# A change to a kernel

A Trainium2 kernel in raw Bass. Each change is traced through the code before it is run; then its result is given, and at the end why.

## The inputs

From the reference program:

~~~python
kernel_name = 'mk_conv_preact_d4_conv_nhwc16_r4_50ad56'
~~~

The reference program's inputs, by name, type and shape:

~~~text
x: float32 [4, 128, 128, 16]
L0_conv_h0: float32 [16, 16, 1, 1]
L0_conv_numerators: float32 [4, 16, 16, 8, 8]
L0_conv_denumerator: float32 [16, 16, 8, 8]
L1_conv_Wq: float32 [8, 8, 16, 4096]
L1_conv_bq: float32 [4096]
L1_conv_Wk: float32 [8, 8, 16, 4096]
L1_conv_bk: float32 [4096]
L1_conv_Wv: float32 [8, 8, 16, 4096]
L1_conv_bv: float32 [4096]
L1_conv_ln_scale: float32 [16]
L1_conv_ln_bias: float32 [16]
L1_conv_Wout: float32 [8, 8, 64, 1024]
L1_conv_bout: float32 [1024]
L2_conv_filters: float32 [3, 3, 16, 16]
L2_conv_bias: float32 [16]
L3_conv_h0: float32 [16, 16, 1, 1]
L3_conv_numerators: float32 [4, 16, 16, 8, 8]
L3_conv_denumerator: float32 [16, 16, 8, 8]
~~~

## The kernel

This version passes the check below. Parts that the changes do not touch are left out, as marked.

~~~python
from contextlib import ExitStack
import numpy as np
import concourse.bass as bass
from concourse import mybir
ALU = mybir.AluOpType
ACT = mybir.ActivationFunctionType
AX = mybir.AxisListType
F32 = mybir.dt.float32
def allocators(nc, ctx, prefix):
    sems = []
    def clear():
        nc.clear_and_free_semaphores(sems)
        nc.all_engine_barrier()
    ctx.callback(clear)
    def sb(name, shape, dt=F32):
        return ctx.enter_context(nc.sbuf_tensor(prefix + name, shape, dt))
    def ps(name, shape):
        return ctx.enter_context(nc.psum_tensor(prefix + name, shape, F32))
    def sem(name):
        sems.append(nc.alloc_semaphore(name=prefix + name))
        return sems[-1]
    return sb, ps, sem
L, FW, B, C = 128, 64, 4, 16
LAGS = 4
ROW = L + LAGS
def dft_tables():
# ... lines 27 to 30 left out
    q = np.tile(np.arange(1, 9), 8).astype(f64)
# ... lines 32 to 67 left out
def patch_tables():
    f64 = np.float64
    u, v = np.repeat(np.arange(8), 8), np.tile(np.arange(8), 8)
# ... lines 71 to 90 left out
GROUPS = L // 4
def split_high(eng, out, src):
    return eng.activation(out, src, ACT.Copy)
def split_low(eng, out, src, high):
    return eng.tensor_tensor(out, src, high.bitcast(F32), ALU.subtract)
def split_product(pe, out, w, x, first, last):
    pe.matmul(out, w[0], x[0], start=first, stop=False)
    pe.matmul(out, w[0], x[1], start=False, stop=False)
    return pe.matmul(out, w[1], x[0], start=False, stop=last)
def build_filters(nc, io, scratch, const):
    QUARTERS, PAIRS = 8, 64
    BLOCKS = [list(range(4 * n, 4 * n + 4)) for n in range(15)] + [[60, 61], [62, 63], [FW]]
    NB = len(BLOCKS)
    KB, PIECES = L // 8, 8
    with ExitStack() as ctx:
# ... lines 106 to 139 left out
        def table_load(eng, blk):
            fws = BLOCKS[blk]
            eng.dma_start(table[:, blk % 2, 0:len(fws)],
                          const["taps"][:, fws[0] * 2 * L:(fws[-1] + 1) * 2 * L]).then_inc(table_in[blk % 2], 16)
        @block.sync
        def _(sp):
            for layer in range(2):
                for ab_ in range(2):
                    src = io[("den", "num")[ab_] + str(layer)].rearrange("(t a) b p q -> t (a b) (p q)", t=2)
                    for t in range(2):
                        sp.dma_start(raw[:, layer * 4 + ab_ * 2 + t, :], src[t]).then_inc(raw_in, 16)
            sp.dma_start(ident[:], const["ident"]).then_inc(raw_in, 16)
            sp.dma_start(inv_h[:], const["inv_h"]).then_inc(consts_in, 16)
# ... lines 153 to 161 left out
            def store(q, jp, piece):
                if piece == 0:
                    for k in range(2):
                        sp.wait_ge(far_out[k], q * KB + 9 + 8 * jp)
                at = slice(GROUPS // PIECES * piece, GROUPS // PIECES * (piece + 1))
                sp.dma_start(scratch["filters"][at, :, q, jp].rearrange("g p n -> p g n"),
                             stage[:, jp, at].rearrange("p g m s k -> p g (m s k)")).then_inc(stored[jp], 16)
            def step(q):
                for blk in range(NB):
                    sp.wait_ge(ab_ready, q * NB + blk - 1)
                    table_load(sp, blk)
                    if 2 <= blk < 10 and not (isinstance(q, int) and q == 1):
                        store(q - 2, 1, blk - 2)
                    if blk >= 10:
                        store(q - 1, 0, blk - 10)
# ... lines 177 to 184 left out
        def transform_taps(q, blk):
            n = q * NB + blk
            nc.tensor.wait_ge(table_in[blk % 2], 16 * (q * (NB // 2) + blk // 2 + 1))
            if not (isinstance(q, int) and n < 2):
                nc.tensor.wait_ge(prod_ready, n - 1)
            for k in range(len(BLOCKS[blk])):
                for part in range(2):
                    mm = nc.tensor.matmul(ab[blk % 2][:, k, part], table[:, blk % 2, k, part],
                                          taps_ab[:, q], start=True, stop=True)
            mm.then_inc(ab_ready, 1)
        LAG_GROUPS, SLOT_UNITS = [range(0)] * NB, [range(0)] * NB
        for n in range(4):
# ... lines 197 to 201 left out
        def lag_tile(half, g):
            return lags[:, half, g // 4 % 2, :, 4 * (g % 4):4 * (g % 4) + 4, :].rearrange("p k i l -> p i k l")
        def to_lags(q, k, g):
# ... lines 205 to 207 left out
            for m in range(4):
# ... lines 209 to 214 left out
                mm = nc.tensor.matmul(hi, re, inv_h[:, 1], start=False, stop=True)
            mm.then_inc(mid_ready, 1)
        def to_slots(q, u):
            kb = u % KB
            if kb == 0:
                nc.tensor.wait_ge(lags_low, q * 16 + u // 2 + 8)
            nc.tensor.wait_ge(far_out[u % 2], q * KB + u // 2 + 1)
            for j in range(2):
                mm = split_product(nc.tensor, far[u % 2][:, :, j], [lags[:, m, j, 2 * (KB - 1 - kb):2 * (KB - kb)].rearrange("p k i l -> p (k i l)") for m in range(2)],
                                   [respread[:, m] for m in range(2)], True, True)
            mm.then_inc(far_ready, 1)
        @block.tensor
        def _(pe):
# ... lines 228 to 234 left out
            def turn_back(q, k, blk):
                if blk == 1:
                    pe.wait_ge(spec_ready, q + 1)
                for g in LAG_GROUPS[blk]:
                    to_lags(q, k, g)
                for u in SLOT_UNITS[blk]:
                    to_slots(q, u)
            def step(q, k):
                for blk in range(NB):
                    transform_taps(q + 1, blk)
                    turn_back(q, k, blk)
# ... lines 246 to 257 left out
            def split_den(q, blk):
                n, f, s = q * NB + blk, len(BLOCKS[blk]), blk % 2
                act.wait_ge(ab_ready, n + 1)
                if not (isinstance(q, int) and n < 2):
                    act.wait_ge(prod_ready, n - 1)
                    act.wait_ge(mag_ready, n - 1)
                nc.scalar.activation(den[:, s, 0:f], ab[s][:, 0:f, :, 0], ACT.Copy)
                nc.scalar.activation(sq[:, s, 0:f], ab[s][:, 0:f, :, 0], ACT.Square).then_inc(den_ready, 1)
            def lags_out(q, g):
                if g % 8 == 0 and not (isinstance(q, int) and q == 0 and g == 0):
                    act.wait_ge(far_ready, q * 2 * KB + 2 * g)
                act.wait_ge(mid_ready, q * 16 + g + 1)
                split_high(nc.scalar, lag_tile(0, g), mid[g % 2][:].rearrange("p i (k l) -> p i k l", l=LAGS)).then_inc(lags_high, 1)
            def slots_out(q, u):
                jp, kb = u // KB, u % KB
                act.wait_ge(far_ready, q * 2 * KB + u + 1)
                if kb == 0 and not (isinstance(q, int) and q == 0):
                    act.wait_ge(stored[jp], 16 * PIECES * q)
                nc.scalar.activation(stage[:, jp, :, :, :, kb], far[u % 2][:].rearrange("p g j (c s) -> p g (j c) s", c=2),
                                     ACT.Copy).then_inc(far_out[u % 2], 1)
            for k in range(2):
                act.sem_inc(far_out[k], 1)
            def step(q):
                for blk in range(NB):
                    split_den(q + 1, blk)
                    for g in LAG_GROUPS[blk]:
                        lags_out(q, g)
                    for u in SLOT_UNITS[blk]:
                        slots_out(q, u)
# ... lines 287 to 299 left out
        def _(dve):
# ... lines 301 to 319 left out
            for layer in range(2):
                at = slice(4 * layer, 4 * layer + 4)
                nc.vector.tensor_tensor(taps_ab[:, at, 1], taps_ab[:, at, 1], h0_taps[:, at], ALU.add).then_inc(taps_ready, 1)
            dve.wait_ge(respread_split, 1)
            split_low(nc.vector, respread[:, 1], respread_raw[:], respread[:, 0]).then_inc(respread_split, 1)
            def quotient(q, blk):
                n, f, s = q * NB + blk, len(BLOCKS[blk]), blk % 2
                dve.wait_ge(den_ready, n + 1)
                if not (isinstance(q, int) and n < 2):
                    dve.wait_ge(quot_ready, n - 1)
                nc.vector.tensor_tensor(straight[:, s, 0:f], ab[s][:, 0:f, :, 1], den[:, s, 0:f], ALU.mult)
                nc.vector.tensor_tensor(crossed[:, s, 0:f, 0], ab[s][:, 0:f, 1, 1], den[:, s, 0:f, 0], ALU.mult)
                nc.vector.tensor_tensor(crossed[:, s, 0:f, 1], ab[s][:, 0:f, 0, 1], den[:, s, 0:f, 1],
                                        ALU.mult).then_inc(prod_ready, 1)
                dve.wait_ge(mag_ready, n + 1)
                nc.vector.reciprocal(rec[:, s, 0:f], mag[:, s, 0:f]).then_inc(rec_ready, 1)
            def lags_rest(q, g):
                dve.wait_ge(lags_high, q * 16 + g + 1)
                split_low(nc.vector, lag_tile(1, g), mid[g % 2][:].rearrange("p i (k l) -> p i k l", l=LAGS), lag_tile(0, g)).then_inc(lags_low, 1)
            def step(q):
                for blk in range(NB):
                    quotient(q + 1, blk)
                    for g in LAG_GROUPS[blk]:
                        lags_rest(q, g)
# ... lines 344 to 351 left out
        def _(pool):
            def magnitude(q, blk):
                n, f, s = q * NB + blk, len(BLOCKS[blk]), blk % 2
                pool.wait_ge(den_ready, n + 1)
                if not (isinstance(q, int) and n < 2):
                    pool.wait_ge(rec_ready, n - 1)
                nc.gpsimd.tensor_tensor(mag[:, s, 0:f], sq[:, s, 0:f, 0], sq[:, s, 0:f, 1], ALU.add).then_inc(mag_ready, 1)
            def combine(q, k):
                magnitude(q, 0)
# ... lines 361 to 380 left out
                nc.gpsimd.tensor_tensor(spec[:, k, 0, :, 0], spec[:, k, 0, :, 0], nyq[:, 1], ALU.subtract)
                nc.gpsimd.tensor_tensor(spec[:, k, 1, :, 0], spec[:, k, 1, :, 0], nyq[:, 0], ALU.add).then_inc(spec_ready, 1)
            combine(0, 0)
            combine(1, 1)
# ... lines 385 to 387 left out
def spectrum(nc, image, source, scratch, const, tag):
    with ExitStack() as ctx:
# ... lines 390 to 404 left out
        freq = [ps(f"freq{k}", [128, B, L]) for k in range(2)]
# ... lines 406 to 430 left out
        def _(dve):
# ... lines 432 to 440 left out
            dve.wait_ge(sum_ready, 1)
            nc.vector.tensor_reduce(mean[:], tot[:].rearrange("p (n s) -> p n s", s=2), AX.X, ALU.add).then_inc(mean_ready, 1)
            dve.wait_ge(mean_ready, 1)
            nc.vector.tensor_tensor(dev[:], sample[:, :, :, 1], mean[:].unsqueeze(2).broadcast_to([128, 32, 2]),
# ... lines 445 to 448 left out
            nc.vector.scalar_tensor_tensor(out=spread[:], in0=sample[:, :, :, 2], scalar=1.0 / 128, in1=dev[:],
                                           op0=ALU.mult, op1=ALU.add).then_inc(spread_ready, 1)
            dve.wait_ge(sum_ready, 2)
            nc.vector.tensor_reduce(var[:], tot[:].rearrange("p (n s) -> p n s", s=2), AX.X, ALU.add).then_inc(var_ready, 1)
            dve.wait_ge(std_ready, 1)
            nc.vector.reciprocal(rstd[:], std[:]).then_inc(rstd_ready, 1)
# ... lines 455 to 463 left out
        def _(act):
            act.wait_ge(var_ready, 1)
            act.wait_ge(zeroed, 1)
            nc.scalar.activation(std[:], var[:], ACT.Sqrt, bias=eps[:, 0:1]).then_inc(std_ready, 1)
            for u in range(2 * C):
                act.wait_ge(freq_ready, u + 1)
                if u >= 4:
                    act.wait_ge(stored[u % 4], 32 * (u // 4))
                nc.scalar.activation(rows[:, u % 4, :, LAGS:ROW], freq[u % 2][:], ACT.Copy).then_inc(rows_ready, 1)
        @block.tensor
        def _(pe):
            def turn_channel(i):
                if i >= 4:
                    pe.wait_ge(cols_ready, i - 3)
                for b in range(B):
                    mm = nc.tensor.transpose(turn[i % 4][:, b], image[:, b, :, i], ident[:])
                mm.then_inc(turn_ready, 1)
            pe.wait_ge(consts_in, 48)
            if source is not None:
# ... lines 483 to 487 left out
            nc.tensor.matmul(tot[:].rearrange("p (n s) -> p n s", s=2), average[:],
                             stats[:].rearrange("p n (s k) -> p n s k", k=3)[:, :, :, 1], start=True, stop=True).then_inc(sum_ready, 1)
            pe.wait_ge(mean_ready, 1)
            pe.wait_ge(spread_ready, 1)
            nc.tensor.matmul(tot[:], average[:], spread[:].rearrange("p n s -> p (n s)"), start=True, stop=True).then_inc(sum_ready, 1)
            for i in range(C):
                pe.wait_ge(cols_ready, i + 1)
                for par in range(2):
                    u = 2 * i + par
                    if u >= 2:
                        pe.wait_ge(rows_ready, u - 1)
                    nc.tensor.matmul(freq[par][:], fwd_w[:, par], cols[:, i], start=True, stop=True).then_inc(freq_ready, 1)
                if i + 4 < C:
                    turn_channel(i + 4)
def convolve(nc, layer, scratch, tag):
    KB, RING, HALVES = L // 8, 4, 2
    RUN = 4 * B * ROW - LAGS
    with ExitStack() as ctx:
# ... lines 506 to 516 left out
        def load(eng, g, k):
            eng.dma_start(filt[0:64, k].rearrange("p h j c n -> p h (j c n)"),
                          scratch["filters"][bass.ds(g, 1), :, 4 * layer:4 * layer + 4].rearrange("o (h p) q j n -> p (o h) (q j n)", h=HALVES)
                          ).then_inc(filt_in[k], 16)
            at = scratch["spectrum"].rearrange("c i s n -> (c i) (s n)")[:, bass.ds(4 * B * ROW * g, 4 * B * ROW)]
            eng.dma_start(shifted[:, k].rearrange("p s b h -> p (s b h)")[:, 0:RUN],
                          bass.AP(tensor=at.tensor, offset=at.offset + 1, ap=[[L * B * ROW, 2 * C], [1, LAGS], [1, RUN]])).then_inc(rows_in[k], 16)
        def block_of(k, lower, column, first):
            return filt[64 * lower:64 * lower + 64, k, :, :, column, KB * first:4 * KB].rearrange("p h j n -> p (h j) n")
        @block.sync
        def _(sp):
            for k in range(RING):
                load(sp, k, k)
            with sp.Fori(1, GROUPS // RING) as n:
                for k in range(RING):
                    sp.wait_ge(group_done, RING * (n - 1) + k + 1)
                    load(sp, RING * n + k, k)
        @block.tensor
        def _(pe):
            def groups(n):
                for k in range(RING):
# ... lines 538 to 545 left out
                    for kb in range(KB):
                        for h in (1, 0):
                            lag = 8 * kb + LAGS * (HALVES - 1 - h)
                            for s in range(4):
                                mm = nc.tensor.matmul(
                                    acc[k][32 * s:32 * s + 32, :, lag:L],
                                    filt[:, k, h, :, :, KB * s + kb].rearrange("p j c -> p (j c)"),
                                    shifted[:, k, s, :, 0:L - lag], start=lag == 0, stop=lag == L - LAGS)
                    mm.then_inc(group_done, 1)
            groups(0)
            with pe.Fori(1, GROUPS // RING) as n:
                groups(n)
        @block.vector
        def _(dve):
            def copy(n, k):
                dve.wait_ge(filt_in[k], 16 * (n + 1))
                first = isinstance(n, int) and n == 0 and k == 0
                nc.vector.tensor_copy(block_of(k, 1, 1, first), block_of(k, 0, 0, first)).then_inc(copied, 1)
            def drain(n, k):
                dve.wait_ge(group_done, RING * n + k + 1)
                if not isinstance(n, int):
                    dve.wait_ge(stored[k], 16 * n)
                nc.vector.tensor_copy(out[:, k], acc[k][:]).then_inc(acc_out[k], 1)
            def dc_and_nyquist():
                dve.wait_ge(filt_in[0], 16)
                nc.vector.tensor_copy(filt[64:128, 0, :, :, 1, 0:KB], filt[0:64, 0, :, :, 1, 0:KB]).then_inc(cleared, 1)
                nc.vector.memset(filt[64:128, 0, :, :, 0, 0:KB], 0.0)
                dve.wait_ge(cleared, 1)
                nc.vector.memset(filt[0:64, 0, :, :, 1, 0:KB], 0.0).then_inc(cleared, 1)
# ... lines 575 to 588 left out
        def _(act):
            def negate(n, k):
                act.wait_ge(filt_in[k], 16 * (n + 1))
                first = isinstance(n, int) and n == 0 and k == 0
                nc.scalar.activation(block_of(k, 1, 0, first), block_of(k, 0, 1, first), ACT.Copy, scale=-1.0).then_inc(negated, 1)
            def store(n, k):
                act.wait_ge(acc_out[k], n + 1)
                act.dma_start(scratch["products"][bass.ds(4 * (RING * n + k), 4)].rearrange("s j c n -> (s j c) n"),
                              out[:, k].rearrange("p b h -> p (b h)")).then_inc(stored[k], 16)
# ... lines 598 to 609 left out
def back_to_image(nc, image, out_dram, scratch, const, tag):
    QUARTERS = 4
    UNITS = [(quarter, b) for quarter in range(QUARTERS) for b in range(B)]
    with ExitStack() as ctx:
# ... lines 614 to 621 left out
        def _(sp):
            sp.dma_start(inv_w[:], const["inv_w"]).then_inc(consts_in, 16)
            for quarter in range(QUARTERS):
                for par in range(2):
                    for c in range(2):
                        sp.dma_start(prod[FW * c:FW * (c + 1), quarter, par].rearrange("p j b h -> p j (b h)"),
                                     scratch["products"][FW * par:FW * (par + 1), 4 * quarter:4 * quarter + 4, c]).then_inc(prod_in[quarter], 16)
        @block.tensor
        def _(pe):
            pe.wait_ge(consts_in, 16)
            for u, (quarter, b) in enumerate(UNITS):
                if b == 0:
                    pe.wait_ge(prod_in[quarter], 16 * 4)
                if u >= 4:
                    pe.wait_ge(added, u - 3)
                for j in range(4):
                    for par in range(2):
                        mm = nc.tensor.matmul(img[u % 4][:, j], prod[:, quarter, par, j, b], inv_w[:, par],
                                              start=par == 0, stop=par == 1)
                mm.then_inc(done, 1)
        @block.vector
        def _(dve):
            for u, (quarter, b) in enumerate(UNITS):
                dve.wait_ge(done, u + 1)
                at = image[:, b, :, 4 * quarter:4 * quarter + 4]
                nc.vector.tensor_tensor(at, at, img[u % 4][:].rearrange("p j w -> p w j"), ALU.add).then_inc(added, 1)
        @block.scalar
        def _(act):
            if out_dram is not None:
                for b in range(B):
                    act.wait_ge(added, 4 * (QUARTERS - 1) + b + 1)
                    act.dma_start(out_dram[b], image[:, b]).then_inc(out_stored, 16)
                act.wait_ge(out_stored, 16 * B)
PATCHES = 1024
N = 512
def slabs(w):
    return w.rearrange("r s c (d n) -> d (s c) r n", d=8)
def moments_tensors(sb, ps):
    return (sb("average", [128, 128]), sb("eps", [128, 1]), sb("stats", [128, B, 8, 6]), sb("dev", [128, B, 16]),
            sb("spread", [128, B, 16]), sb("var", [128, B]), sb("std", [128, B]), ps("tot", [128, B, 16]))
def to_patches(nc, io, image, mean, rstd, raw, scratch, const, tag):
    with ExitStack() as ctx:
# ... lines 664 to 674 left out
        def _(sp):
            sp.dma_start(ident[:], const["ident"]).then_inc(ident_in, 16)
            sp.dma_start(average[:], const["average_groups"]).then_inc(average_in, 16)
            sp.dma_start(raw[:, 0], slabs(io["Wq"])[0]).then_inc(next_in, 16)
            for half in range(2):
                sp.wait_ge(moved, 8 * half + 8)
                sp.dma_start(scratch["patches"][half], xt[:, :, N * half:N * half + N]).then_inc(stored, 16)
            sp.wait_ge(stored, 32)
            sp.wait_ge(next_in, 16)
        @block.tensor
        def _(pe):
            pe.wait_ge(ident_in, 16)
            for t in range(16):
                if t >= 4:
                    pe.wait_ge(moved, t - 3)
                for k in range(4):
                    b, ww = (4 * t + k) // 16, (4 * t + k) % 16
                    mm = nc.tensor.transpose(turn[t % 4][:, k], image[:, b, 8 * ww:8 * ww + 8, :].rearrange("h s c -> h (s c)"),
                                             ident[:])
                mm.then_inc(turned, 1)
            pe.wait_ge(average_in, 16)
            pe.wait_ge(stats_ready, 8 * B)
            nc.tensor.matmul(tot[:], average[:], sample[:, :, :, 1], start=True, stop=True).then_inc(sum_ready, 1)
            pe.wait_ge(step, 5)
            nc.tensor.matmul(tot[:], average[:], spread[:], start=True, stop=True).then_inc(sum_ready, 1)
        @block.scalar
        def _(act):
            for t in range(16):
                act.wait_ge(turned, t + 1)
                nc.scalar.activation(xt[:, :, 64 * t:64 * t + 64], turn[t % 4][:].rearrange("p k (h r) -> p r (k h)", r=8),
                                     ACT.Copy).then_inc(moved, 1)
            act.wait_ge(step, 6)
            nc.scalar.activation(std[:], var[:], ACT.Sqrt, bias=eps[:, 0:1]).then_inc(std_ready, 1)
        @block.vector
        def _(dve):
# ... lines 710 to 714 left out
            dve.wait_ge(sum_ready, 1)
            nc.vector.tensor_reduce(mean[:], tot[:], AX.X, ALU.add).then_inc(step, 1)
            dve.wait_ge(step, 2)
            nc.vector.tensor_tensor(dev[:], sample[:, :, :, 1], mean[:].unsqueeze(2).broadcast_to([128, B, 16]),
# ... lines 719 to 722 left out
            nc.vector.scalar_tensor_tensor(out=spread[:], in0=sample[:, :, :, 2], scalar=1.0 / 128, in1=dev[:],
                                           op0=ALU.mult, op1=ALU.add).then_inc(step, 1)
            dve.wait_ge(sum_ready, 2)
            nc.vector.tensor_reduce(var[:], tot[:], AX.X, ALU.add).then_inc(step, 1)
            dve.wait_ge(std_ready, 1)
            nc.vector.reciprocal(rstd[:], std[:]).then_inc(step, 1)
            dve.wait_ge(step, 7)
def patch_correlate(nc, io, half, x, mean, rstd, raw, store, sums, scratch, const, tag):
    with ExitStack() as ctx:
# ... lines 732 to 735 left out
        to_freq = [sb(f"to_freq_{n}", [128, 2, 2, 128], R32) for n in "qk"]
        gather = sb("gather", [128, 64])
        whole = sb("whole", [128, N])
        src = [sb(f"src_{n}", [128, 2, 2, N], R32) for n in "qk"]
# ... lines 740 to 743 left out
        freq = [[ps(f"freq_{n}{d}", [128, N]) for d in range(2)] for n in "qk"]
# ... lines 745 to 751 left out
        o_done, o_out, sums_zero, summed = sem("o_done"), sem("o_out"), sem("sums_zero"), sem("summed")
        block = ctx.enter_context(nc.Block())
        w_dram = [slabs(io["Wq"]), slabs(io["Wk"])]
        xs = raw[1]
        to_freq_raw = [qf[:, 0, n, 0:256] for n in range(2)]
        STEPS = 16
        @block.sync
        def _(sp):
            for n, name in enumerate(("patch_q", "patch_k")):
                sp.dma_start(to_freq_raw[n], const[name]).then_inc(transforms_in, 16)
            if half == 0:
                sp.dma_start(xs, scratch["patches"][half]).then_inc(x_in, 16)
            for n, name in enumerate(("bq", "bk")):
                for e in range(2):
                    sp.dma_start(bias[n][64 * e:64 * e + 64], io[name].rearrange("(d a p h) -> a p d h", d=8, a=2, h=4)[e]
                                 ).then_inc(bias_in, 16)
            sp.dma_start(gather[:], const["patch_back"]).then_inc(consts_in, 16)
            sp.wait_ge(x_low, 2)
            sp.dma_start(raw[1], w_dram[1][0]).then_inc(raw_in[1], 16)
            with sp.Fori(1, 8) as d:
                for n in range(2):
                    sp.wait_ge(low[n], 2 * d)
                    sp.dma_start(raw[n], w_dram[n][d]).then_inc(raw_in[n], 16)
        def slab(n, g):
            return raw[n].rearrange("p r (e h) -> p r h e", h=4)[:, :, 2 * g:2 * g + 2, :]
        @block.tensor
        def _(pe):
            def project(n, t, k):
                if n or not (isinstance(t, int) and t == 0):
                    pe.wait_ge(out[n], 2 * t + (k if n else k - 1))
                if k == 0:
                    pe.wait_ge(low[n], t + 1)
                for r in range(8):
                    mm = split_product(pe, acc[n][k][:], [w[n][:, m, r, k] for m in range(2)], [x[:, m, r] for m in range(2)],
                                       r == 0, r == 7)
                mm.then_inc(done[n], 1)
            def transform(n, t, k):
                pe.wait_ge(src_low, 4 * t + 2 * n + k + 1)
                pe.wait_ge(pf_ready if n else qf_out, 2 * t + k)
                for d in range(2):
                    mm = split_product(pe, freq[n][d][:], [to_freq[n][:, m, d] for m in range(2)],
                                       [src[n][:, k, m] for m in range(2)], True, True)
                mm.then_inc(kf_done if n else qf_done, 1)
            def back(t, k):
                pe.wait_ge(pf_ready, 2 * t + k + 1)
                pe.wait_ge(o_out, 2 * t + k)
                for d in range(2):
                    mm = pe.matmul(o_ps[64 * d:64 * d + 64], gather[:], pf[:, k, d], start=True, stop=True)
                mm.then_inc(o_done, 1)
            def step(t, first):
                project(0, t, 0)
                if not first:
                    transform(1, t - 1, 1)
                project(0, t, 1)
                if not first:
                    back(t - 1, 0)
                transform(0, t, 0)
                project(1, t, 0)
                transform(0, t, 1)
                if not first:
                    back(t - 1, 1)
                project(1, t, 1)
                transform(1, t, 0)
            pe.wait_ge(consts_in, 16)
            pe.wait_ge(consts_low, 2)
            pe.wait_ge(x_low, 2)
            step(0, True)
            step(1, False)
            with pe.Fori(1, 8) as d:
                step(2 * d, False)
                step(2 * d + 1, False)
            transform(1, STEPS - 1, 1)
            back(STEPS - 1, 0)
            back(STEPS - 1, 1)
        @block.scalar
        def _(act):
            def split(n, t, g):
                if n or t >= 2:
                    act.wait_ge(raw_in[n], 16 * (t // 2 + n))
                if t:
                    act.wait_ge(done[n], 2 * t)
                split_high(nc.scalar, w[n][:, 0], slab(n, g)).then_inc(high[n], 1)
            def evacuate(n, t, k):
                act.wait_ge(done[n], 2 * t + k + 1)
                if t:
                    if n:
                        act.wait_ge(kf_done, 2 * t + k - 1)
                    else:
                        act.wait_ge(qf_done, 2 * t + k - 1)
                at = 2 * (t % 2) + k
                nc.scalar.activation(src[n][:, k, 0], acc[n][k][:], ACT.Identity, bias=bias[n][:, t // 2, at:at + 1]
                                     ).then_inc(src_high, 1)
                act.wait_ge(src_low, 4 * t + 2 * n + k)
                nc.scalar.activation(whole[:], acc[n][k][:], ACT.Identity, bias=bias[n][:, t // 2, at:at + 1]).then_inc(out[n], 1)
            def spectrum_out(t, k):
                act.wait_ge(qf_done, 2 * t + k + 1)
                if t:
                    act.wait_ge(pf_ready, 2 * t + k - 1)
                for d in range(2):
                    op = nc.scalar.activation(qf[:, k, d], freq[0][d][:], ACT.Copy)
                op.then_inc(qf_out, 1)
            split(0, 0, 0)
            act.wait_ge(transforms_in, 32)
            for n in range(2):
                split_high(nc.scalar, to_freq[n][:, 0].rearrange("p d f -> p (d f)"), to_freq_raw[n]).then_inc(consts_high, 1)
            for b in range(2):
                act.wait_ge(scaled, b + 1)
                split_high(nc.scalar, x[:, 0, :, 256 * b:256 * b + 256], xs[:, :, 256 * b:256 * b + 256]).then_inc(x_high, 1)
            act.wait_ge(bias_in, 64)
            split(1, 0, 0)
            act.wait_ge(consts_low, 2)
            for t in range(STEPS):
                evacuate(0, t, 0)
                evacuate(0, t, 1)
                spectrum_out(t, 0)
                if t + 1 < STEPS:
                    split(0, t + 1, (t + 1) % 2)
                evacuate(1, t, 0)
                spectrum_out(t, 1)
                evacuate(1, t, 1)
                if t + 1 < STEPS:
                    split(1, t + 1, (t + 1) % 2)
        @block.vector
        def _(dve):
            def split(n, t, g):
                dve.wait_ge(high[n], t + 1)
                split_low(nc.vector, w[n][:, 1], slab(n, g), w[n][:, 0]).then_inc(low[n], 1)
            def product(t, k):
                dve.wait_ge(kf_done, 2 * t + k + 1)
                dve.wait_ge(qf_out, 2 * t + k + 1)
                for d in range(2):
                    op = nc.vector.tensor_tensor(pf[:, k, d], freq[1][d][:], qf[:, k, d], ALU.mult)
                op.then_inc(pf_ready, 1)
            def pixels_out(t, k, d, g):
                dve.wait_ge(o_done, 2 * t + k + 1)
                flat = store[:].rearrange("p h d n -> p (h d n)")
                at = dve.snap(d * N + (2 * g + k) * 8 * N)
                nc.vector.tensor_copy(flat[:, bass.ds(at, N)], o_ps[:]).then_inc(o_out, 1)
            def step(t, d, g, first, last):
                if not first:
                    product(t - 1, 1)
                    pixels_out(t - 1, 0, d - 1 if g == 0 else d, 1 - g)
                    pixels_out(t - 1, 1, d - 1 if g == 0 else d, 1 - g)
                if not last:
                    split(0, t + 1, 1 - g)
                product(t, 0)
                if not last:
                    split(1, t + 1, 1 - g)
            dve.memset(sums[:], 0.0).then_inc(sums_zero, 1)
            if half == 0:
                dve.wait_ge(x_in, 16)
            for b in range(2):
                at = slice(256 * b, 256 * b + 256)
                n = 2 * half + b
                nc.vector.tensor_scalar(xs[:, :, at], xs[:, :, at], mean[:, n:n + 1], rstd[:, n:n + 1],
                                        ALU.subtract, ALU.mult).then_inc(scaled, 1)
            for n in range(2):
                dve.wait_ge(consts_high, n + 1)
                split_low(nc.vector, to_freq[n][:, 1].rearrange("p d f -> p (d f)"), to_freq_raw[n],
                          to_freq[n][:, 0].rearrange("p d f -> p (d f)")).then_inc(consts_low, 1)
            for b in range(2):
                at = slice(256 * b, 256 * b + 256)
                dve.wait_ge(x_high, b + 1)
                split_low(nc.vector, x[:, 1, :, at], xs[:, :, at], x[:, 0, :, at]).then_inc(x_low, 1)
            split(1, 0, 0)
            step(0, 0, 0, True, False)
            step(1, 0, 1, False, False)
            with dve.Fori(1, 7) as d:
                step(2 * d, d, 0, False, False)
                step(2 * d + 1, d, 1, False, False)
            step(14, 7, 0, False, False)
            step(15, 7, 1, False, True)
            product(15, 1)
            pixels_out(15, 0, 7, 1)
            pixels_out(15, 1, 7, 1)
        @block.gpsimd
        def _(pool):
            def rest(t, n, k):
                pool.wait_ge(src_high, 4 * t + 2 * n + k + 1)
                pool.wait_ge(out[n], 2 * t + k + 1)
                split_low(nc.gpsimd, src[n][:, k, 1], whole[:], src[n][:, k, 0]).then_inc(src_low, 1)
            def add(t, d, head):
                pool.wait_ge(o_out, 2 * t + head % 2 + 1)
                pool.wait_ge(summed, 2 * t + head % 2 + 1)
                flat = store[:].rearrange("p h d n -> p (h d n)")
                at = pool.snap(d * N + head * 8 * N)
                nc.gpsimd.tensor_tensor(sums[:, head], sums[:, head], flat[:, bass.ds(at, N)], ALU.add).then_inc(summed, 1)
            def step(t, d, g, first):
                rest(t, 0, 0)
                rest(t, 0, 1)
                if not first:
                    for k in range(2):
                        add(t - 1, d if g else d - 1, 2 * (1 - g) + k)
                rest(t, 1, 0)
                rest(t, 1, 1)
            pool.wait_ge(high[0], 1)
            split_low(nc.gpsimd, w[0][:, 1], slab(0, 0), w[0][:, 0]).then_inc(low[0], 1)
            pool.wait_ge(sums_zero, 1)
            pool.sem_inc(summed, 1)
            step(0, 0, 0, True)
            step(1, 0, 1, False)
            with pool.Fori(1, 8) as d:
                step(2 * d, d, 0, False)
                step(2 * d + 1, d, 1, False)
            for k in range(2):
                add(STEPS - 1, 7, 2 + k)
def patch_norm(nc, io, store, sums, rstd, raw, const, tag):
    with ExitStack() as ctx:
        sb, ps, sem = allocators(nc, ctx, tag)
        over_dims = sb("over_dims", [128, 128])
        eps = sb("eps", [128, 1])
        square = sb("square", [128, 2, 2, N])
        std = sb("std", [128, 3, N])
        mean_ps = [ps(f"mean_ps{h}", [128, N]) for h in range(4)]
        var_ps = [ps(f"var_ps{h}", [128, N]) for h in range(4)]
        const_in, eps_set, mean_ready, centred = sem("const_in"), sem("eps_set"), sem("mean_ready"), sem("centred")
        squared, summed, std_ready, done = sem("squared"), sem("summed"), sem("std_ready"), sem("done")
        next_in = sem("next_in")
        block = ctx.enter_context(nc.Block())
        TILES = [(h, d) for h in range(4) for d in range(0, 8, 2)]
        @block.sync
        def _(sp):
            sp.dma_start(over_dims[:], const["over_dims"]).then_inc(const_in, 16)
            for k in range(2):
                sp.dma_start(raw[:, k], slabs(io["Wv"])[k]).then_inc(next_in, 16)
            sp.wait_ge(next_in, 32)
        @block.tensor
        def _(pe):
            pe.wait_ge(const_in, 16)
            for h in range(4):
                pe.matmul(mean_ps[h][:], over_dims[:], sums[:, h], start=True, stop=True).then_inc(mean_ready, 1)
            for t, (h, d) in enumerate(TILES):
                pe.wait_ge(squared, t + 1)
                for e in range(2):
                    mm = pe.matmul(var_ps[h][:], over_dims[:], square[:, t % 2, e], start=d + e == 0, stop=d + e == 7)
                mm.then_inc(summed, 1)
        @block.vector
        def _(dve):
            dve.memset(eps[:], 1e-6).then_inc(eps_set, 1)
            def inverse(h):
                dve.wait_ge(std_ready, h + 1)
                nc.vector.reciprocal(rstd[:, h], std[:, h]).then_inc(done, 1)
            for t, (h, d) in enumerate(TILES):
                dve.wait_ge(mean_ready, h + 1)
                nc.vector.tensor_tensor(store[:, h, d:d + 2], store[:, h, d:d + 2],
                                        mean_ps[h][:].unsqueeze(1).broadcast_to([128, 2, N]), ALU.subtract).then_inc(centred, 1)
                if d == 4 and h:
                    inverse(h - 1)
# ... lines 1000 to 1002 left out
            def root(h):
                act.wait_ge(summed, 4 * h + 4)
                nc.scalar.activation(std[:, h] if h < 3 else rstd[:, h], var_ps[h][:], ACT.Sqrt, bias=eps[:, 0:1]
                                     ).then_inc(std_ready, 1)
# ... lines 1007 to 1014 left out
def patch_values(nc, io, x, store, rstd, raw, const, tag):
    with ExitStack() as ctx:
# ... lines 1017 to 1029 left out
        STEPS = 16
        @block.sync
        def _(sp):
            for e in range(2):
                at = slice(64 * e, 64 * e + 64)
                sp.dma_start(bv[at], io["bv"].rearrange("(d a p h) -> a p d h", d=8, a=2, h=4)[e]).then_inc(vec_in, 16)
                for k, name in enumerate(("ln_scale", "ln_bias")):
                    with nc.allow_non_contiguous_dma(reason="16 values"):
                        sp.dma_start(scale_shift[at, :, k], io[name].rearrange("(o d a) -> a o d", o=1, a=2)[e].broadcast_to([64, 8])
                                     ).then_inc(vec_in, 16)
            with sp.Fori(1, 4) as n:
                for k in range(2):
                    sp.wait_ge(low, 4 * n + 2 * k - 2)
                    sp.dma_start(raw[:, k], w_dram[2 * n + k]).then_inc(raw_in[k], 16)
        def slab(t):
            return raw[:, t // 2 % 2].rearrange("p r (e h) -> p r h e", h=4)[:, :, 2 * (t % 2):2 * (t % 2) + 2, :]
        @block.tensor
        def _(pe):
            with pe.Fori(0, 8) as d:
                for g in range(2):
                    pe.wait_ge(low, 2 * d + g + 1)
                    for k in range(2):
                        pe.wait_ge(used, 4 * d + 2 * g + k + 1)
                        for r in range(8):
                            mm = split_product(pe, v_ps[2 * g + k][:], [w[:, g, m, r, k] for m in range(2)],
                                               [x[:, m, r] for m in range(2)], r == 0, r == 7)
                        mm.then_inc(v_done, 1)
        @block.gpsimd
        def _(pool):
            for t in range(4 * 8):
                d, head = t // 4, t % 4
                if t >= 2:
                    pool.wait_ge(affine_ready, t - 1)
                if t == 3:
                    pool.wait_ge(inverted, 1)
                nc.gpsimd.tensor_tensor(normed[:, t % 2], store[:, head, d], rstd[:, head], ALU.mult).then_inc(normed_ready, 1)
        @block.scalar
        def _(act):
            def split(t):
                if t >= 4:
                    act.wait_ge(raw_in[t // 2 % 2], 16 * (t // 4))
                if t >= 2:
                    act.wait_ge(v_done, 2 * t - 2)
                split_high(nc.scalar, w[:, t % 2, 0], slab(t)).then_inc(high, 1)
# ... lines 1074 to 1086 left out
        def _(dve):
            def split(t):
                dve.wait_ge(high, t + 1)
                split_low(nc.vector, w[:, t % 2, 1], slab(t), w[:, t % 2, 0]).then_inc(low, 1)
# ... lines 1091 to 1095 left out
            for t in range(32):
# ... lines 1097 to 1099 left out
                nc.vector.scalar_tensor_tensor(out=store[:, head, d], in0=v_ps[head][:], scalar=bv[:, d, head:head + 1],
                                               in1=affine[:, t % 2], op0=ALU.add, op1=ALU.mult).then_inc(used, 1)
                if t % 2 and t // 2 + 2 < STEPS:
                    split(t // 2 + 2)
def patch_project(nc, io, half, store, next_raw, scratch, const, tag):
    with ExitStack() as ctx:
# ... lines 1106 to 1118 left out
        TILES = [(d, h) for d in range(8) for h in range(4)]
        @block.sync
        def _(sp):
            def load(d, h):
                for e in range(2):
                    sp.dma_start(raw[64 * e:64 * e + 64, h % 2], w_dram[h, d, e]).then_inc(raw_in[h % 2], 16)
            def load_next(row):
                if half == 0:
                    sp.dma_start(next_raw[:, 0, row], slabs(io["Wq"])[0][:, row]).then_inc(next_in, 16)
                    sp.dma_start(next_raw[:, 1, row], scratch["patches"][1][:, row]).then_inc(next_in, 16)
# ... lines 1129 to 1150 left out
        def _(act):
            for t, (d, h) in enumerate(TILES):
                k = t % 2
                act.wait_ge(raw_in[k], 32 * (t // 2 + 1))
                if t >= 2:
                    act.wait_ge(done, t - 1)
                split_high(nc.scalar, w[:, k, 0], raw[:, k].rearrange("p (c r s) -> p r s c", r=8, s=8))
                split_high(nc.scalar, u[:, k, 0], store[:, h, d]).then_inc(high, 1)
        @block.vector
        def _(dve):
            for t, (d, h) in enumerate(TILES):
                k = t % 2
                dve.wait_ge(high, t + 1)
                split_low(nc.vector, w[:, k, 1], raw[:, k].rearrange("p (c r s) -> p r s c", r=8, s=8), w[:, k, 0])
                split_low(nc.vector, u[:, k, 1], store[:, h, d], u[:, k, 0]).then_inc(low, 1)
            dve.wait_ge(bias_in, 16 * 8)
            dve.wait_ge(xt_in, 16)
            for r in range(8):
                dve.wait_ge(acc_done, r + 1)
                nc.vector.scalar_tensor_tensor(out=xt[:, r], in0=acc[r][:], scalar=bout[:, r:r + 1], in1=xt[:, r],
                                               op0=ALU.add, op1=ALU.add).then_inc(summed, 1)
        @block.tensor
        def _(pe):
            def tile(t, k, first, last):
                pe.wait_ge(low, t + 1)
                for r in range(8):
                    mm = split_product(pe, acc[r][:], [w[:, k, m, r].rearrange("p s c -> p (s c)") for m in range(2)],
                                       [u[:, k, m] for m in range(2)], first, last)
                    if last:
                        mm.then_inc(acc_done, 1)
                if not last:
                    mm.then_inc(done, 1)
            tile(0, 0, True, False)
            tile(1, 1, False, False)
# ... lines 1185 to 1189 left out
def local_conv(nc, io, image, scratch, const, tag):
    with ExitStack() as ctx:
# ... lines 1192 to 1227 left out
        def _(pool):
            pool.memset(band[:], 0.0)
            pool.memset(cross[:], 0.0).then_inc(zeroed, 1)
            pool.memset(padded[:, :, 0:18:17, :], 0.0).then_inc(border, 1)
            pool.wait_ge(border, 1)
            pool.memset(padded[:, :, :, 0:L + 2:L + 1], 0.0).then_inc(border, 1)
# ... lines 1234 to 1256 left out
        def _(pe):
            pe.wait_ge(average_in, 16)
            pe.wait_ge(stats_ready, 8 * B)
            nc.tensor.matmul(tot[:], average[:], sample[:, :, :, 1], start=True, stop=True).then_inc(sum_ready, 1)
            pe.wait_ge(step, 5)
            nc.tensor.matmul(tot[:], average[:], spread[:], start=True, stop=True).then_inc(sum_ready, 1)
            pe.wait_ge(border, 2)
            pe.wait_ge(w_in, 16 * 28)
            pe.wait_ge(ident_in, 16)
            def turn_tile(t):
                pe.wait_ge(res_ready, t + 1)
                if t >= 3:
                    pe.wait_ge(moved, t - 2)
                for k in range(4):
                    mm = nc.tensor.transpose(turn[t % 3][:, k], res[:, t % 3, k], ident[:])
                mm.then_inc(turned, 1)
            for t in range(16):
                b, w4 = t // 4, t % 4
# ... lines 1275 to 1280 left out
                if w4 == 0:
                    pe.wait_ge(edge_in[b], 16 * 6)
                nc.tensor.matmul(acc[t % 3][:], cross[:], edge[:, b, 4 * w4:4 * w4 + 4], start=False, stop=True).then_inc(acc_done, 1)
                if t >= 1:
                    turn_tile(t - 1)
            turn_tile(15)
        @block.vector
        def _(dve):
# ... lines 1289 to 1293 left out
            dve.wait_ge(sum_ready, 1)
            nc.vector.tensor_reduce(mean[:], tot[:], AX.X, ALU.add).then_inc(step, 1)
            dve.wait_ge(step, 2)
            nc.vector.tensor_tensor(dev[:], sample[:, :, :, 1], mean[:].unsqueeze(2).broadcast_to([128, B, 16]),
# ... lines 1298 to 1301 left out
            nc.vector.scalar_tensor_tensor(out=spread[:], in0=sample[:, :, :, 2], scalar=1.0 / 128, in1=dev[:],
                                           op0=ALU.mult, op1=ALU.add).then_inc(step, 1)
            dve.wait_ge(sum_ready, 2)
            nc.vector.tensor_reduce(var[:], tot[:], AX.X, ALU.add).then_inc(step, 1)
            dve.wait_ge(std_ready, 1)
            nc.vector.reciprocal(rstd[:], std[:]).then_inc(step, 1)
# ... lines 1308 to 1313 left out
            for t in range(16):
# ... lines 1315 to 1317 left out
                nc.vector.scalar_tensor_tensor(
                    out=res[:, t % 3].rearrange("p w (h r) -> p (w h) r", r=8), in0=acc[t % 3][:].rearrange("p w (h r) -> p (w h) r", r=8),
                    scalar=bias[:, 0:1], in1=xt[:, :, 64 * t:64 * t + 64].rearrange("p r n -> p n r"),
                    op0=ALU.add, op1=ALU.add).then_inc(res_ready, 1)
def build(nc, io, const, out):
    scratch = {
        "filters": nc.dram_tensor("filters_dram", (GROUPS, 128, 8, 2, 256), F32, kind="Internal").ap(),
        "spectrum": nc.dram_tensor("spectrum_dram", (2, C, L, B * ROW), F32, kind="Internal").ap(),
        "products": nc.dram_tensor("products_dram", (L, C, 2, B * L), F32, kind="Internal").ap(),
        "patches": nc.dram_tensor("patches_dram", (2, 128, 8, N), F32, kind="Internal").ap(),
    }
    build_filters(nc, io, scratch, const)
    with nc.sbuf_tensor("mean1", [128, B], F32) as mean, nc.sbuf_tensor("rstd1", [128, B], F32) as rstd:
        with nc.sbuf_tensor("raw_weights", [128, 2, 8, 512], F32) as raw:
            with nc.sbuf_tensor("image0", [128, B, L, C], F32) as image:
# ... lines 1333 to 1338 left out
    with nc.sbuf_tensor("image1", [128, B, L, C], F32) as image:
# ... lines 1340 to 1343 left out
def patch_mixer(nc, io, half, mean, rstd, raw, scratch, const):
    with nc.sbuf_tensor(f"xn{half}", [128, 2, 8, N], R32) as x, nc.sbuf_tensor(f"store{half}", [128, 4, 8, N], F32) as store:
        with nc.sbuf_tensor(f"sums{half}", [128, 4, N], F32) as sums:
            patch_correlate(nc, io, half, x, mean, rstd, raw, store, sums, scratch, const, f"q{half}_")
            with nc.sbuf_tensor(f"rstds{half}", [128, 4, N], F32) as rstds:
                patch_norm(nc, io, store, sums, rstds, raw, const, f"ln{half}_")
                patch_values(nc, io, x, store, rstds, raw, const, f"v{half}_")
        patch_project(nc, io, half, store, raw, scratch, const, f"o{half}_")
INPUTS = {
# ... lines 1353 to 1358 left out
def kernel(**inputs):
# ... lines 1360 to 1365 left out
    for name, short in INPUTS.items():
        a = _np.ascontiguousarray(inputs[name])
        arrays[f"in_{name}"] = a
        io[short] = nc.dram_tensor(f"in_{name}", a.shape, _mybir.dt.from_np(a.dtype), kind="ExternalInput").ap()
    for layer in range(2):
        io[f"num{layer}"] = io[f"num{layer}"][0]
    for name, table in {**dft_tables(), **patch_tables()}.items():
        a = _np.ascontiguousarray(table.astype(_np.float32))
        arrays[f"const_{name}"] = a
        const[name] = nc.dram_tensor(f"const_{name}", a.shape, _mybir.dt.float32, kind="ExternalInput").ap()
    out = nc.dram_tensor("out_dram", (4, 128, 128, 16), _mybir.dt.float32, kind="ExternalOutput").ap()
# ... lines 1377 to 1380 left out
~~~

## The check

Each version is built for the chip and then run in the instruction-level simulator with its race detector on. The run must end, and the outputs must be finite and agree with the reference within bounds. A version can fail by a data race, a semaphore race, a deadlock, NaN or inf, wrong values, a read of memory that it has not written, or a refusal by the build. The simulator fills memory that was never written with NaN and refuses most reads of bytes that still belong to an earlier tile.

## Change 1, to the kernel above

~~~diff
--- before.py
+++ after.py
@@ -788,9 +788,10 @@
             def transform(n, t, k):
                 pe.wait_ge(src_low, 4 * t + 2 * n + k + 1)
                 pe.wait_ge(pf_ready if n else qf_out, 2 * t + k)
-                for d in range(2):
-                    mm = split_product(pe, freq[n][d][:], [to_freq[n][:, m, d] for m in range(2)],
-                                       [src[n][:, k, m] for m in range(2)], True, True)
+                for p, (a, b) in enumerate(((0, 0), (0, 1), (1, 0))):
+                    for d in range(2):
+                        dim = slice(64 * d, 64 * d + 64)
+                        mm = pe.matmul(freq[n][d][:], to_freq[n][dim, a, d], src[n][dim, k, b], start=p == 0, stop=p == 2)
                 mm.then_inc(kf_done if n else qf_done, 1)
             def back(t, k):
                 pe.wait_ge(pf_ready, 2 * t + k + 1)
@@ -800,18 +801,18 @@
                 mm.then_inc(o_done, 1)
             def step(t, first):
                 project(0, t, 0)
+                project(0, t, 1)
+                transform(0, t, 0)
                 if not first:
                     transform(1, t - 1, 1)
-                project(0, t, 1)
+                project(1, t, 0)
                 if not first:
                     back(t - 1, 0)
-                transform(0, t, 0)
-                project(1, t, 0)
+                project(1, t, 1)
                 transform(0, t, 1)
+                transform(1, t, 0)
                 if not first:
                     back(t - 1, 1)
-                project(1, t, 1)
-                transform(1, t, 0)
             pe.wait_ge(consts_in, 16)
             pe.wait_ge(consts_low, 2)
             pe.wait_ge(x_low, 2)
@@ -867,8 +868,8 @@
                 if t + 1 < STEPS:
                     split(0, t + 1, (t + 1) % 2)
                 evacuate(1, t, 0)
+                evacuate(1, t, 1)
                 spectrum_out(t, 1)
-                evacuate(1, t, 1)
                 if t + 1 < STEPS:
                     split(1, t + 1, (t + 1) % 2)
         @block.vector
~~~

### Trace

1. Hunks in order.
 - `transform`: per d, full-height products become 64-row products, `to_freq[n][dim, a, d]` with `src[n][dim, k, b]`, interleaved over d into banks `freq[n][0]` and `freq[n][1]`. The waits and the increment of `qf_done`/`kf_done` keep their values.
 - PE `step`: the order becomes project(0,0), project(0,1), transform(0,t,0), transform(1,t-1,1), project(1,0), back(t-1,0), project(1,1), transform(0,t,1), transform(1,t,0), back(t-1,1).
 - ACT loop: `evacuate(1, t, 1)` moves ahead of `spectrum_out(t, 1)`.

2. Are the operands of `transform` legal and equivalent? The pairs (0,0), (0,1), (1,0) match `split_product`. K=64 starting at partition 0 or 64 is an allowed row tile. The two row tiles write different [128, 512] fp32 tensors, one 2 KiB bank each, so the row-tile collision in the Trainium skill's PSUM page does not apply. `start` at p=0 and `stop` at p=2 hold for each bank. The last matmul carries the increment, and the skill's TensorE page states that matmuls complete in program order. Equality of values needs zeros in the other 64 rows of each `to_freq` block. `patch_tables` is partly left out, but the bias load (`bias[n][64 * e:64 * e + 64]`) puts dimension e on those rows, which agrees with the new slices.

3. Does the ACT move break an order? `src_high` and `src_low` count (0,0), (0,1), (1,0), (1,1) per t, and the four evacuations keep that order. `evacuate(1,t,1)` waits for `done[1]` 2t+2, `kf_done` 2t and `src_low` 4t+3. None of these needs `spectrum_out(t,1)`: PE's project(1,t,1) waits for `out[1]` 2t+1, given by `evacuate(1,t,0)`. ACT alone forms no cycle here.

4. PE at t=0 (`first` True). project(0,0,0), project(0,0,1), then transform(0,0,0) waiting for `src_low` 1. Pool's rest(0,0,0) gives it. project(1,0,0); project(1,0,1) after `out[1]` 1; transform(0,0,1) after `src_low` 2 and `qf_out` 1; transform(1,0,0) after `src_low` 3. Pool's step 0 has no `add`, so rest(0,1,0) follows rest(0,0,1) directly and gives 3. rest(0,1,1) later gives 4. Step 0 ends.

5. PE at t=1. project(0,1,0) and project(0,1,1) need `out[0]` 1 and 2 and `low[0]` 2, all reachable: DVE's step 0 runs split(0,1). transform(0,1,0) waits for `src_low` 5, from Pool rest(1,0,0). transform(1,0,1) waits for `src_low` 4 and `pf_ready` 1, from product(0,0). project(1,1,0) needs `out[1]` 2. back(0,0) waits for `pf_ready` 1 and `o_out` 0. project(1,1,1) waits for `out[1]` 3, from evacuate(1,1,0), which needs `src_low` 6, given by rest(1,0,1). transform(0,1,1) waits for `src_low` 6 and `qf_out` 3, from spectrum_out(1,0).

6. Next on PE is transform(1,1,0): `pe.wait_ge(src_low, 4 * t + 2 * n + k + 1)` = 7. Who gives the seventh? Only Pool's rest(1,1,0); all increments of `src_low` are in `rest`. What stands before it on Pool? In `step(1, 0, 1, False)` the queue is rest(1,0,0), rest(1,0,1), add(0,0,0), add(0,0,1), rest(1,1,0).

7. Do both adds pass? `pool.wait_ge(o_out, 2 * t + head % 2 + 1)` with t=0 gives 1 for head 0 and 2 for head 1. `o_out` is raised only in `pixels_out`. pixels_out(0,0) follows back(0,0), so 1 arrives. pixels_out(0,1) waits `dve.wait_ge(o_done, 2 * t + k + 1)` = 2, which needs back(0,1).

8. Where is back(0,1) now? It is the last call of PE step 1, after transform(1,1,0). PE waits for `src_low` 7 held by Pool; Pool waits for `o_out` 2 held by DVE; DVE waits for `o_done` 2 held by PE. In the old order `back(t - 1, 1)` stood before `project(1, t, 1)` and `transform(1, t, 0)`, so this cycle did not exist.

9. Could an initial increment break the cycle? The printed pre-increment on Pool is `pool.sem_inc(summed, 1)`, which affects only `summed`. The left-out lines 745 to 751 lie among declarations; nothing printed raises `o_out`, `o_done` or `src_low` elsewhere. Every engine queue here is waited in program order, so no schedule lets Pool take rest(1,1,0) ahead of add(0,0,1).

10. The row-tiled transform closes on separate banks and in-order completion, and the ACT move closes on unchanged counts. The certain fault is the three-engine cycle at t=1, met on every schedule before any output is written. The forecast is that the run stops with PE, Pool and DVE waiting on each other.

Verdict before the run: it deadlocks (chance of passing: 3 in 100).

### Result

The version deadlocked.

~~~text
DeadlockException: Deadlock detected!
simulate(): machine quiescent with 8 timeline(s) still parked — deadlock:
  Core 0: PL waits for DVE, DVE waits for PE, PE waits for PL.
  The program has branches, so an instruction said to be still to come may never run.
  Core 0: PL is stuck at I-9271 (EventSemaphore, just before kernel.py:939): q0_o_out (Sem126) is 1 and must be >= 2. DVE I-9105 (TensorCopy, kernel.py:890) would add 1, but DVE is stuck at it; 10 more instructions would add to it.
  Core 0: DVE is stuck at I-9105 (TensorCopy, kernel.py:890): q0_o_done (Sem125) is 1 and must be >= 2. PE I-8171 (Matmult, kernel.py:800) would add 1, but comes 9 instructions after I-8161, where PE is stuck; 6 more instructions would add to it.
  Core 0: PE is stuck at I-8161 (EventSemaphore, just before kernel.py:794): q0_src_low (Sem124) is 6 and must be >= 7. PL I-9275 (TensorTensor, kernel.py:95) would add 1, but comes 3 instructions after I-9271, where PL is stuck; 9 more instructions would add to it.
  Core 0: ACT is stuck at I-8596 (Activation, kernel.py:846): q0_src_low (Sem124) is 6 and must be >= 7. PL I-9275 (TensorTensor, kernel.py:95) would add 1, but comes 3 instructions after I-9271, where PL is stuck; 9 more instructions would add to it.
  Core 0: SP is stuck at I-16157 (FusedRegOps, just before kernel.py:774): q0_low_q (Sem110) is 2 and must be >= 4. DVE I-9107 (TensorTensor, kernel.py:95) would add 1, but comes 1 instruction after I-9105, where DVE is stuck; 3 more instructio
~~~

## Trying a fix

Step 8 found this cycle: Pool's o_out is 1 of 2, DVE's o_done 1 of 2, PE's src_low 6 of 7. SP's cut line is downstream. The repair must issue back(t - 1, 1) before transform(1, t, 0); only that order changes.

~~~diff
--- before.py
+++ after.py
@@ -811,7 +811,7 @@
                 project(1, t, 1)
                 transform(0, t, 1)
-                transform(1, t, 0)
                 if not first:
                     back(t - 1, 1)
+                transform(1, t, 0)
             pe.wait_ge(consts_in, 16)
             pe.wait_ge(consts_low, 2)
~~~

back(t - 1, 1) needs pf_ready 2t and o_out 2t - 1, both obtainable before rest(t, 1, 0). Its o_done then frees DVE, both adds and src_low 4t + 3, which also releases evacuate(1, t, 1). Counts and buffer waits stay in order. The main risk is a fault hidden by the deadlock: the 64-row products rely on zeros in left-out patch_tables lines. The bias layout supports them, so a pass is likely. Chance of passing: 88 in 100.

The patched version passed the check.

The run confirms that this order clears the cycle and that no second fault lay behind it in the simulator; it was not run on a chip. The patch cures the fault and gives up only the change's placing of `transform(1, t, 0)` ahead of `back(t - 1, 1)`. By the code, moving Pool's second `add` behind both `rest(t, 1, ·)` calls would also serve (not run), so the word "must" in the try is too strong. The try also says that `back(t - 1, 1)` frees both adds; only the second waits for it, since the first needs `o_out` 2t - 1, which follows from `back(t - 1, 0)`. The forecast's zeros in `patch_tables` were a guess, which the values bear out.

## Why change 1 failed

The deciding rule comes from the code: each engine meets its waits in program order, so a call cannot stand ahead of the one that lets another engine release it. Before the change, `back(t - 1, 1)` stood before `transform(1, t, 0)` on PE, which let Pool's second `add` pass. A chip would hang too, because the Trainium skill's page on debugging hangs lists an unsatisfiable set of semaphore waits as a cause.

The trace in hindsight. Steps 6 to 8 decided it and hold.

Step 2 rested partly on a guess: it inferred zeros in the other 64 rows of `to_freq` from the bias layout, while `patch_tables` is partly left out. The patched version keeps the row-sliced `transform`, so in the simulator its values and operands are settled; the chip is not. Step 9 rested on left-out declarations, and the message agrees: the pending givers that it names are instructions of DVE, PE and Pool (PL). The ACT move closed in step 3 also stands in the patched version.

To carry over. When calls on one engine's queue are reordered, list for each moved wait the engine that raises it and everything ahead of that increment on its own queue, then follow those waits back to see whether any ends behind the moved call.
